# A change to a kernel

A Trainium2 kernel in raw Bass. Each change is traced through the code before it is run; then its result is given, and at the end why.

## The inputs

From the reference program:

~~~python
kernel_name = 'mk_decoder_preln_d1_seqx_r4_f80cf7'
~~~

The reference program's inputs, by name, type and shape:

~~~text
x: float32 [4, 512, 256]
ctx_1024: float32 [4, 512, 256]
L0_attn_w_qkv: float32 [256, 3072]
L0_attn_w_out: float32 [1024, 256]
L0_ffn_w_router: float32 [256, 8]
L0_ffn_w1: float32 [8, 256, 512]
L0_ffn_w3: float32 [8, 256, 512]
L0_ffn_w2: float32 [8, 512, 256]
L0_ffn_sw1: float32 [256, 512]
L0_ffn_sw3: float32 [256, 512]
L0_ffn_sw2: float32 [512, 256]
~~~

## The kernel

This version passes the check below. Parts that the changes do not touch are left out, as marked.

~~~python
from contextlib import ExitStack
import concourse.bass as bass
import concourse.mybir as mybir
from concourse.alu_op_type import AluOpType as ALU
# ... lines 5 to 10 stand in the diff
B, S, D = 4, 512, 256
T = B * S
NT = T // P
QT = S // P
DC = D // P
H = 16
DH = 64
HP = H * DH // P
W = 64
KW = W + P
XD = D // H
XS = 6 * XD
HG = 4
NG = H // HG
# ... lines 25 to 30 stand in the diff
def decoder_layer(nc, x, ctx, w_qkv, w_out, w_router, w1, w3, w2, sw1, sw3, sw2, out):
    with ExitStack() as es:
        def sb(name, shape, dt=F32):
            return es.enter_context(nc.sbuf_tensor(name, shape, dt))
        def sem(name):
            return es.enter_context(nc.semaphore(name))
        ps = es.enter_context(nc.psum_tensor("ps", [P, 8, 512], F32))
# ... lines 38 to 44 stand in the diff
        rstd = sb("rstd", [P, NT])
# ... lines 46 to 92 stand in the diff
        c_loaded = sem("c_loaded")
        stats_ready, mv_ready, var_ready, std_ready = sem("stats_ready"), sem("mv_ready"), sem("var_ready"), sem("std_ready")
        rstd_ready, xn_ready = sem("rstd_ready"), sem("xn_ready")
        turned, xnT_ready = sem("turned"), sem("xnT_ready")
        zeroed, consts_ready = sem("zeroed"), sem("consts_ready")
        hi_ready, rest1_ready, mid_ready, parts_ready = sem("hi_ready"), sem("rest1_ready"), sem("mid_ready"), sem("parts_ready")
        parts_stored = [sem("parts_stored0"), sem("parts_stored1")]
        wqkv_loaded, wo_loaded = sem("wqkv_loaded"), sem("wo_loaded")
        q_filled, k_filled, v_filled = sem("q_filled"), sem("k_filled"), sem("v_filled")
        q_ready, k_ready, v_ready = sem("q_ready"), sem("k_ready"), sem("v_ready")
        scores_filled, max_ready, exp_done = sem("scores_filled"), sem("max_ready"), sem("exp_done")
        rinv_ready, probs_ready = sem("rinv_ready"), sem("probs_ready")
        prT_filled, prT_ready = sem("prT_filled"), sem("prT_ready")
        oT_filled, oT_ready, y_filled = sem("oT_filled"), sem("oT_ready"), sem("y_filled")
        x1_ready = sem("x1_ready")
        split_loaded = [sem(f"split_loaded{g}") for g in range(NG)]
        vp_ready = sem("vp_ready")
        xs_filled = sem("xs_filled")
        nmax_ready, part1_ready, m2_ready = sem("nmax_ready"), sem("part1_ready"), sem("m2_ready")
        m2T_filled, m2T_ready, m_loaded = sem("m2T_filled"), sem("m2T_ready"), sem("m_loaded")
# ... lines 113 to 129 stand in the diff
                for s, v in x_waits(t):
                    dve.wait_ge(s, v)
                nc.vector.bn_stats(stats[:, t, :], xs[:, t, :]).then_inc(stats_ready, 1)
            dve.wait_ge(stats_ready, NT * (n + 1))
            for t in range(NT):
                nc.vector.bn_aggr(mv[:, t, :], stats[:, t, :]).then_inc(mv_ready, 1)
            dve.wait_ge(mv_ready, NT * (n + 1))
            nc.vector.tensor_scalar(rstd[:, :], mv[:, :, 1], EPS, None, ALU.add).then_inc(var_ready, 1)
# ... lines 138 to 140 left out
            for t in range(NT):
# ... lines 142 to 146 left out
        def turn(pe, src, b, c, bank, done):
            for t in range(QT):
                mm = nc.tensor.transpose(ps[:, bank, t * P:(t + 1) * P], src[:, QT * b + t, c * P:(c + 1) * P], ident[:])
# ... lines 150 to 156 left out
        bank_of = {use: RING[n % 3] for n, use in enumerate(order)}
        def bank_left(use, hp, last):
            at = order.index(use)
            if last and order[at - 3][0] in "qkv" and order[at - 3][1] == 0:
                at -= 3
            if at < 3:
                return [(x1_ready, 1 + 2 * B * hp), (v_ready, B * hp + 1)]
            name, b, i = order[at - 3]
# ... lines 165 to 170 stand in the diff
            for b in range(B):
                sp.dma_start(xs[:, QT * b:QT * (b + 1), :], x_in[b]).then_inc(x_loaded[b], 16)
            for c in range(DC):
                sp.dma_start(wqkv[:, c, :, :], wqkv_in[c, :, :, 0, :]).then_inc(wqkv_loaded, 16)
            sp.dma_start(wo[:, :], wo_in[0]).then_inc(wo_loaded, 16)
            sp.dma_start(cs[:, :, :], c_in).then_inc(c_loaded, 16)
            def store_parts(scr, n0):
                for n in range(B * DC):
                    b, c = n // DC, n % DC
# ... lines 180 to 185 stand in the diff
                for c in range(DC):
                    sp.dma_start(wqkv[:, c, :, :], wqkv_in[c, :, :, hp + 1, :]).then_inc(wqkv_loaded, 16)
                sp.wait_ge(y_filled, hp * 2 * B + 2 * B)
                sp.dma_start(wo[:, :], wo_in[hp + 1]).then_inc(wo_loaded, 16)
            store_parts(scr_q, B * DC)
            for i in range(2):
                sp.wait_ge(parts_stored[i], 16 * 3 * B * DC)
            def load_split(b, g):
                hs = slice(HG * g, HG * (g + 1))
                ts = bass.ds(b * S, S)
                for rows, parts, scr, dst in ((0, (0, 1, 2), scr_q, qp), (3 * XD, (0, 1), scr_q, qp), (5 * XD, (0,), scr_q, qp)):
                    n = XD * len(parts)
                    src = scr.rearrange("h i d t -> (i d) h t")[0:n, hs, ts]
                    sp.dma_start(dst[rows:rows + n, hs, :], src).then_inc(split_loaded[g], 16)
                for seg, i in enumerate((0, 0, 0, 1, 1, 2)):
                    src = scr_k[hs, i, :, ts].rearrange("h d t -> d h t")
                    sp.dma_start(kp[XD * seg:XD * (seg + 1), hs, :], src).then_inc(split_loaded[g], 16)
            def load_max(n, g):
# ... lines 204 to 209 stand in the diff
            with sp.Fori(0, B - 1) as b:
                for g in range(NG):
                    n = b * NG + g
# ... lines 213 to 239 stand in the diff
                           allow_small_or_imprecise_dtypes=True).then_inc(consts_ready, 1)
            nc.gpsimd.memset(qa[:], 0.0).then_inc(consts_ready, 1)
            nc.gpsimd.memset(qb[:], 0.0).then_inc(consts_ready, 1)
# ... lines 243 to 249 stand in the diff
            nc.gpsimd.affine_select(out=ident[:], in_=ident[:], compare_op=ALU.not_equal, fill=1.0, base=0,
                                    pattern=[[-1, P]], channel_multiplier=1).then_inc(zeroed, 1)
# ... lines 252 to 264 stand in the diff
                    pool.wait_ge(rinv_ready, n + 1)
                    for t in range(QT):
                        cur = pr[:, b % 2, t, :, W:]
                        inv = rinv[:, b % 2, 2 * t:2 * t + 2].unsqueeze(2).to_broadcast([P, 2, KW])
                        nc.gpsimd.tensor_tensor(cur, cur, inv, ALU.mult).then_inc(probs_ready, 1)
            pool.wait_ge(c_loaded, 16)
            def values(b):
                src = cs[:, bass.ds(b * QT, QT), :].rearrange("p t (h d) -> p t h d", h=H)
                for t in range(QT):
                    nc.gpsimd.tensor_copy(vp[:, t, :, 0:XD], src[:, t]).then_inc(vp_ready, 1)
            values(0)
# ... lines 276 to 281 stand in the diff
            for n in range(B * DC):
                b, c = n // DC, n % DC
                act.wait_ge(turned, n + 1)
                nc.scalar.activation(xnT[:, c, b * S:(b + 1) * S], ps[:, n, :], ACT.Copy).then_inc(xnT_ready, 1)
            def split_scalar(n0, turned0, scale):
                for n in range(B * DC):
                    act.wait_ge(turned, turned0 + n + 1)
                    if n0 + n >= 2:
                        act.wait_ge(parts_stored[n % 2], 48 * ((n0 + n) // 2))
                    nc.scalar.activation(part[:, n % 2, 0, :], ps[:, n, :], ACT.Copy, scale=scale).then_inc(hi_ready, 1)
                    act.wait_ge(rest1_ready, n0 + n + 1)
                    nc.scalar.activation(part[:, n % 2, 1, :], rest[:, n % 2, :], ACT.Copy).then_inc(mid_ready, 1)
# ... lines 294 to 302 left out
            def copy_q(n, b):
                act.wait_ge(q_filled, n + 1)
                bank = bank_of["q", b, 0]
# ... lines 306 to 332 left out
            def cross_group(n, more):
                for u in range(16):
# ... lines 335 to 339 left out
                    if u == 7 and more:
                        copy_mT(n + 1)
                act.wait_ge(pv_done, 4 * n + 4)
                nc.scalar.activation(xoT[:, :], ps[:, 6, :], ACT.Copy).then_inc(xoT_ready, 1)
            with act.Fori(0, B - 1) as b:
                for g in range(NG):
                    cross_group(b * NG + g, True)
            for g in range(NG):
                cross_group((B - 1) * NG + g, g < NG - 1)
            ln_scalar(act, 2)
            for n in range(B * DC):
                b, c = n // DC, n % DC
# ... lines 352 to 370 stand in the diff
            def split_vector(n0, scale):
                for n in range(B * DC):
                    dve.wait_ge(hi_ready, n0 + n + 1)
                    nc.vector.scalar_tensor_tensor(rest[:, n % 2, :], ps[:, n, :], scale, part[:, n % 2, 0, :],
                                                   ALU.mult, ALU.subtract).then_inc(rest1_ready, 1)
                    dve.wait_ge(mid_ready, n0 + n + 1)
                    nc.vector.tensor_tensor(part[:, n % 2, 2, :], rest[:, n % 2, :], part[:, n % 2, 1, :],
                                            ALU.subtract).then_inc(parts_ready, 1)
            split_vector(0, 1.0)
            def copy_kv(n, b):
                for filled, ready, name in ((k_filled, k_ready, "k"), (v_filled, v_ready, "v")):
                    dve.wait_ge(filled, n + 1)
                    dst = kt[:, b % 2, W:] if name == "k" else vv[:, b % 2, :, :].rearrange("p t n -> p (t n)")
# ... lines 384 to 392 left out
            def copy_prT(n, b):
                for t in range(QT):
                    src = ps[:, bank_of["pT", b, t], :].rearrange("p (h k q) -> p h k q", h=2, k=2)
# ... lines 396 to 453 left out
            def cross_group(n, b, g, more):
                if more:
# ... lines 456 to 458 left out
            with dve.Fori(0, B - 1) as b:
                for g in range(NG):
                    cross_group(b * NG + g, b, g, True)
            for g in range(NG):
                cross_group((B - 1) * NG + g, B - 1, g, g < NG - 2)
            ln_vector(dve, 2, lambda t: [(x2_ready, B * NG)] if t == 0 else [])
            steps = [0]
            def then(op):
# ... lines 467 to 524 stand in the diff
                turn(pe, xn, b, c, n, turned)
            pe.wait_ge(c_loaded, 16)
            for n in range(B * DC):
                pe.wait_ge(xnT_ready, n + 1)
                turn(pe, cs, n // DC, n % DC, n, turned)
            def await_bank(use, hp, last):
                for s, v in bank_left(use, hp, last):
                    pe.wait_ge(s, v)
                return ps[:, bank_of[use], :]
            def project(b, hp, last, first=False):
# ... lines 535 to 537 left out
                for s, filled in ((0, q_filled), (1, k_filled), (2, v_filled)):
                    use = ("qkv"[s], b, 0)
                    o = ps[:, bank_of[use], :] if first else await_bank(use, hp, last)
                    if s < 2:
                        for c in range(DC):
                            mm = nc.tensor.matmul(o, wqkv[:, c, s, :], xnT[:, c, b * S:(b + 1) * S], start=(c == 0), stop=(c == DC - 1))
                    else:
                        for t in range(QT):
                            for c in range(DC):
                                k0 = b * S + t * P
                                mm = nc.tensor.matmul(o[:, t * P:(t + 1) * P], xnT[:, c, k0:k0 + P], wqkv[:, c, 2, :],
                                                      start=(c == 0), stop=(c == DC - 1))
                    mm.then_inc(filled, 1)
            def scores(n, b):
                pe.wait_ge(q_ready, 2 * n + 2)
                pe.wait_ge(k_ready, n + 1)
                for t in range(QT):
                    if b >= 1:
                        pe.wait_ge(exp_done, 2 * QT * (n - 1) + 2 * t + 2)
                    for h in range(2):
# ... lines 558 to 560 left out
                        mm = nc.tensor.matmul(o, q, kt[:, b % 2, t * P:t * P + KW], start=False, stop=True)
                    mm.then_inc(scores_filled, 1)
            def attend(n, b, hp, last):
                for t in range(QT):
                    use = ("pT", b, t)
                    pe.wait_ge(probs_ready, QT * n + t + 1)
                    bank = await_bank(use, hp, last)
                    for h in range(2):
                        for k in ((1,) if t == 0 else (0, 1)):
                            o = bank[:, (2 * h + k) * P:(2 * h + k + 1) * P]
                            mm = nc.tensor.transpose(o, pr[:, b % 2, t, h, k * P:(k + 1) * P], ident[:])
# ... lines 572 to 574 left out
                for t in range(QT):
                    w = KW if t < QT - 1 else P
                    for h in range(2):
                        mm = nc.tensor.matmul(ps[h * DH:(h + 1) * DH, 6, t * P:t * P + w], vv[:, b % 2, t, h * DH:(h + 1) * DH],
                                              prT[:, h, t, 0:w], start=(t == 0), stop=(t == QT - 1), skip_group_check=True)
                mm.then_inc(oT_filled, 1)
            def project_out(n, b, hp, last):
                pe.wait_ge(oT_ready, n + 1)
                pe.wait_ge(wo_loaded, 16 * hp + 16)
                for i in range(2):
                    bank = await_bank(("y", b, i), hp, last)
                    for j in range(2):
                        t = 2 * i + j
                        mm = nc.tensor.matmul(bank[:, j * D:(j + 1) * D], oT[:, t * P:(t + 1) * P], wo[:, :],
# ... lines 589 to 610 left out
            def cross_scores(n, g, u):
# ... lines 612 to 615 left out
                for j in range(2):
                    mm = nc.tensor.matmul(ps[:, 2 * (u % 2) + j, :], qp[0:XS, hh, (2 * q2 + j) * P:(2 * q2 + j + 1) * P],
                                          kp[0:XS, hh, :], start=True, stop=True)
                mm.then_inc(xs_filled, 1)
            def turn_max(n, par, left=0):
                pe.wait_ge(m2_ready, n + 1)
                if left:
                    pe.wait_ge(x2_ready, left)
                for t in range(QT):
                    o = ps[0:2 * HG, 7, t * P // 2:(t + 1) * P // 2].bitcast(BF16)
                    src = xm2[:, par, :, :, t].rearrange("p i h -> p (i h)")
                    mm = nc.tensor.transpose(o, src, ident_b[:])
                mm.then_inc(m2T_filled, 1)
            def cross_exp_scores(n, g, u):
# ... lines 630 to 636 stand in the diff
                pe.wait_ge(ex_ready, 16 * n + 4 * k + 4)
                for h in range(HG):
                    mm = nc.tensor.matmul(ps[32 * h:32 * h + 32, 6, :], vp[:, k, HG * g + h, :], ex[:, k % 2, h, :],
                                          start=(k == 0), stop=(k == QT - 1), skip_group_check=True)
                mm.then_inc(pv_done, 1)
            pe.wait_ge(parts_ready, 2 * B * DC)
# ... lines 643 to 647 left out
            def cross_group(n, b, g, more, more_max):
# ... lines 649 to 667 left out
                for t in range(QT):
                    mm = nc.tensor.transpose(ps[:, 7, t * P:(t + 1) * P], xoT[:, t * P:(t + 1) * P], ident[:])
                mm.then_inc(xoN_filled, 1)
            with pe.Fori(0, B - 1) as b:
                for g in range(NG):
                    cross_group(b * NG + g, b, g, True, True)
            for g in range(NG):
                cross_group((B - 1) * NG + g, B - 1, g, g < NG - 2, g < NG - 1)
            for n in range(B * DC):
                b, c = n // DC, n % DC
                pe.wait_ge(xn_ready, 2 * NT + QT * (b + 1))
                turn(pe, xn, b, c, n, turned)
            pe.wait_ge(wr_loaded, 16)
# ... lines 681 to 724 stand in the diff
def kernel(**inputs):
    import numpy as _np
    import concourse.bacc as _bacc
    from concourse import mybir as _mybir
    from concourse.bass_utils import run_bass_kernel_spmd as _run
    nc = _bacc.Bacc("TRN2", target_bir_lowering=False, num_devices=1)
    arrays, args = {}, []
    for name in _INS:
        a = _np.ascontiguousarray(inputs[name])
        arrays[f"in_{name}_dram"] = a
        args.append(nc.dram_tensor(f"in_{name}_dram", a.shape, _mybir.dt.from_np(a.dtype), kind="ExternalInput").ap())
    for i, (shape, dtype) in enumerate(_OUTS):
# ... lines 737 to 741 left out
~~~

## The check

Each version is built for the chip and then run in the instruction-level simulator with its race detector on. The run must end, and the outputs must be finite and agree with the reference within bounds. A version can fail by a data race, a semaphore race, a deadlock, NaN or inf, wrong values, a read of memory that it has not written, or a refusal by the build. The simulator fills memory that was never written with NaN and refuses most reads of bytes that still belong to an earlier tile.

## Change 1, to the kernel above

~~~diff
--- before.py
+++ after.py
@@ -5,6 +5,7 @@
 F32 = mybir.dt.float32
 BF16 = mybir.dt.bfloat16
 U32 = mybir.dt.uint32
+I32 = mybir.dt.int32
 ACT = mybir.ActivationFunctionType
 AXX = mybir.AxisListType.X
 P = 128
@@ -25,6 +26,11 @@
 NE = 8
 F = 512
 FC = F // P
+TOP = 2
+MT = (TOP * T + NE * (P - 1)) // P
+assert MT % 2 == 1
+SLOTS = MT * P
+SHARED_FIRST = 2
 EPS = 1e-5
 MASKED = -3.0e38
 RING = (4, 5, 7)
@@ -38,7 +44,6 @@
         xs = sb("xs", [P, NT, D])
         xn = sb("xn", [P, NT, D])
         xnT = sb("xnT", [P, DC, T])
-        cs = sb("cs", [P, NT, D])
         stats = sb("stats", [P, NT, 6])
         mv = sb("mv", [P, NT, 2])
         std = sb("std", [P, NT])
@@ -46,47 +51,94 @@
         ident = sb("ident", [P, P])
         ident_b = sb("ident_b", [P, P], BF16)
         mask = sb("mask", [P, 2, KW], BF16)
-        wqkv = sb("wqkv", [P, DC, 3, P])
-        wo = sb("wo", [P, D])
-        qa = sb("qa", [P, 2, S])
-        qb = sb("qb", [P, 2, S])
-        kt = sb("kt", [P, 2, W + S])
-        vv = sb("vv", [P, 2, QT, P])
-        pr = sb("pr", [P, 2, QT, 2, 2 * P])
-        prT = sb("prT", [P, 2, QT, KW])
-        oT = sb("oT", [P, S])
+        WREG = NE * DC * F
+        region_a = sb("region_a", [P, 2 * WREG])
+        region_b = sb("region_b", [P, 19200])
+        def planner(region):
+            at = [0]
+            def view(*shape, dt=F32):
+                n = 1
+                for k in shape:
+                    n *= k
+                words = n if dt is F32 else n // 2
+                ap = region[:, at[0]:at[0] + words]
+                at[0] += words
+                assert at[0] <= region.shape[1], (at[0], region.shape)
+                ap = ap if dt is F32 else ap.bitcast(dt)
+                names = "abcd"[:len(shape)]
+                return ap.rearrange(f"p ({' '.join(names)}) -> p {' '.join(names)}", **dict(zip(names[1:], shape[1:])))
+            return view
+        view = planner(region_a)
+        wqkv = view(DC, 3, P)
+        wo = view(D)
+        qa = view(2, S)
+        qb = view(2, S)
+        kt = view(2, W + S)
+        vv = view(2, QT, P)
+        pr = region_a[:, 8192:8192 + 4096].rearrange("p (i t h k) -> p i t h k", i=2, t=QT, h=2)
+        prT = view(2, QT, KW)
+        oT = view(S)
         nmax = sb("nmax", [P, 2, 2 * QT])
         rsum = sb("rsum", [P, 2, 2 * QT])
         rinv = sb("rinv", [P, 2, 2 * QT])
-        part = sb("part", [P, 2, 3, S], BF16)
-        rest = sb("rest", [P, 2, S])
-        qp = sb("qp", [XS + 2, H, S], BF16)
-        kp = sb("kp", [XS + 2, H, S], BF16)
-        vp = sb("vp", [P, QT, H, 32])
-        ex = sb("ex", [P, 2, HG, S])
+        view = planner(region_b)
+        cs = view(NT, D)
+        qp = view(H, S, dt=BF16)
+        kp = view(H, S, dt=BF16)
+        vp = view(QT, H, 32)
+        view_split = planner(region_b)
+        view_split(3 * NT * D + 2048)
+        part = view_split(2, 3, S, dt=BF16)
+        rest = view_split(2, S)
+        ex = view(2, HG, S)
+        xoT = view(S)
         xnm = sb("xnm", [P, 2, HG, QT])
         xm2 = sb("xm2", [P, 2, 2, HG, QT], BF16)
         xmT = sb("xmT", [2 * HG, S], BF16)
-        xoT = sb("xoT", [P, S])
         xr = sb("xr", [P, QT, HG])
         xo = sb("xo", [P, QT, HG, XD])
+        view = planner(region_a)
+        w1s = view(NE, DC * F)
+        w3s = view(NE, DC * F)
+        view = planner(region_b)
+        w2s = view(NE, FC * D)
+        wa = view(DC, F)
+        wb = view(DC, F)
+        wc = view(FC, D)
+        gt = view(2, S)
+        ht = view(2, FC, S)
+        xg, xgT = xn[:, 0:2, :], xn[:, 2:4, :].rearrange("p i (c t) -> p i c t", c=DC)
+        yrow, yg = xn[:, 4:6, :], xn[:, 6:10, :]
+        gs = gt
+        hid = ht[:, 0, 0:2, :]
+        hidT = ht[:, 0, 2:4, :].rearrange("p i (m t) -> p i m t", m=FC)
         wr = sb("wr", [P, DC, NE])
-        wa = sb("wa", [P, 2, DC, F])
-        wb = sb("wb", [P, 2, DC, F])
-        wc = cs[:, 0:2 * FC, :].rearrange("p (e c) d -> p e c d", e=2)
-        gt = prT[:, :, :, :].rearrange("p h t k -> p (h t k)")[:, 0:2 * S].rearrange("p (i s) -> p i s", i=2)
-        ht = pr[:, :, :, :, :].rearrange("p a b c d -> p (a b c d)").rearrange("p (i m s) -> p i m s", i=2, m=FC)
+        lmax = sb("lmax", [P, NT])
         lg = sb("lg", [P, NT, NE])
-        lmax = sb("lmax", [P, NT])
-        pe8 = sb("pe8", [P, NT, NE])
         top = sb("top", [P, NT, 8])
         tix = sb("tix", [P, NT, 8], U32)
-        tixf = sb("tixf", [P, NT, 2])
+        tixf = sb("tixf", [P, NT, TOP])
         gsum = sb("gsum", [P, NT])
-        gate = sb("gate", [P, NT, 2])
+        gate = sb("gate", [P, NT, TOP])
         iota8 = sb("iota8", [P, NE])
-        hot = sb("hot", [P, 2, NT, NE])
-        cw = sb("cw", [P, NT, NE])
+        iota_mt = sb("iota_mt", [1, MT])
+        hot = sb("hot", [P, TOP, NT, NE])
+        sel = sb("sel", [P, NT, NE])
+        before = sb("before", [P, P])
+        ones = sb("ones", [P, P])
+        run = sb("run", [P, 2, 8 + NT, NE])
+        tiles_f = sb("tiles_f", [P, NE])
+        tiles_i = sb("tiles_i", [P, NE], I32)
+        ends = sb("ends", [P, 2, 4 + NE])
+        slot_e = sb("slot_e", [P, NT, NE])
+        slot_f = sb("slot_f", [P, TOP, NT])
+        slot = sb("slot", [P, TOP, NT], U32)
+        owner_e = sb("owner_e", [1, MT, NE - 1])
+        owner_f = sb("owner_f", [1, MT])
+        owner = sb("owner", [1, MT], I32)
+        zrow = sb("zrow", [P, D])
+        xsort = nc.dram_tensor("xsort", (SLOTS, D), F32, kind="Internal").ap()
+        ysort = nc.dram_tensor("ysort", (SLOTS, D), F32, kind="Internal").ap()
         scr_q = nc.dram_tensor("scr_q", (H, 3, XD, T), BF16, kind="Internal").ap()
         scr_k = nc.dram_tensor("scr_k", (H, 3, XD, T), BF16, kind="Internal").ap()
         x_loaded = [sem(f"x_loaded{b}") for b in range(B)]
@@ -113,17 +165,25 @@
         st_filled, ex_ready, pv_done = sem("st_filled"), sem("ex_ready"), sem("pv_done")
         xoT_ready, xoN_filled, xr_ready, xo_ready, x2_ready = sem("xoT_ready"), sem("xoN_filled"), sem("xr_ready"), sem("xo_ready"), sem("x2_ready")
         wr_loaded, logits_filled, route = sem("wr_loaded"), sem("logits_filled"), sem("route")
-        e_ready, exp_e_ready = sem("e_ready"), sem("exp_e_ready")
-        expert_loaded = [sem("expert_loaded0"), sem("expert_loaded1")]
+        e_ready, exp_e_ready, counts_filled, sel_ready = sem("e_ready"), sem("exp_e_ready"), sem("counts_filled"), sem("sel_ready")
+        owner_ready, slots_ready, xsort_zeroed, xsorted = sem("owner_ready"), sem("slots_ready"), sem("xsort_zeroed"), sem("xsorted")
+        w13_loaded, w2_loaded, shared_loaded = sem("w13_loaded"), sem("w2_loaded"), sem("shared_loaded")
         h_filled, silu_ready, h_ready = sem("h_filled"), sem("silu_ready"), sem("h_ready")
         e_filled, e_added, x3_stored = sem("e_filled"), sem("e_added"), sem("x3_stored")
+        rows_loaded = [sem("rows_loaded0"), sem("rows_loaded1")]
+        rowsT_filled, rowsT_ready, g13_filled, g_ready = sem("rowsT_filled"), sem("rowsT_ready"), sem("g13_filled"), sem("g_ready")
+        hid_ready, hidT_filled, hidT_ready, yrow_filled, yrow_ready = sem("hid_ready"), sem("hidT_filled"), sem("hidT_ready"), sem("yrow_filled"), sem("yrow_ready")
+        y_stored = [sem("y_stored0"), sem("y_stored1")]
+        y_gathered = [sem(f"y_gathered{i}") for i in range(4)]
+        combined = sem("combined")
         x_in = x.rearrange("b (t p) d -> b p t d", p=P)
         c_in = ctx.rearrange("b (t p) d -> p (b t) d", p=P)
         y_out = out.rearrange("b (t p) d -> b p t d", p=P)
         wqkv_in = w_qkv.rearrange("(c p) (s h n) -> c p s h n", p=P, s=3, h=HP)
         wo_in = w_out.rearrange("(h p) n -> h p n", p=P)
         w1_in, w3_in = (w.rearrange("e (c p) f -> e p c f", p=P) for w in (w1, w3))
-        w2_in = w2.rearrange("e (c p) d -> e p c d", p=P)
+        w2_in = w2.rearrange("e (c p) d -> p e c d", p=P)
+        xsort_t, ysort_t = (r.rearrange("(j p) d -> j p d", p=P) for r in (xsort, ysort))
         sw1_in, sw3_in, sw2_in = (w.rearrange("(c p) f -> p c f", p=P) for w in (sw1, sw3, sw2))
         def ln_vector(dve, n, x_waits):
             for t in range(NT):
@@ -165,6 +225,14 @@
             n = (hp + 1) * B if name in "qkv" and b == 0 else hp * B + b
             return {"q": [(q_ready, 2 * n + 2)], "k": [(k_ready, n + 1)], "v": [(v_ready, n + 1)],
                     "pT": [(prT_ready, 7 * n + 2 * i + 1)], "y": [(x1_ready, 2 * n + i + 2)]}[name]
+        def slot_steps(eng, step):
+            def two(i, last=False):
+                step(2 * i + 1, 1, True, i)
+                step(2 * i + 2, 0, not last, i)
+            two(0)
+            with eng.Fori(1, MT // 2 - 1) as i:
+                two(i)
+            two(MT // 2 - 1, last=True)
         block = es.enter_context(nc.Block())
         @block.sync
         def _(sp):
@@ -180,6 +248,9 @@
                     sp.wait_ge(parts_ready, n0 + n + 1)
                     for i in range(3):
                         sp.dma_start(scr[c * 8:(c + 1) * 8, i, :, b * S:(b + 1) * S], part[:, n % 2, i, :]).then_inc(parts_stored[n % 2], 16)
+            sp.wait_ge(zeroed, 1)
+            sp.dma_start(xsort.rearrange("(j p) d -> p j d", p=P),
+                         zrow[:, :].unsqueeze(1).to_broadcast([P, MT, D])).then_inc(xsort_zeroed, 16)
             store_parts(scr_k, 0)
             with sp.Fori(0, HP - 1) as hp:
                 sp.wait_ge(v_filled, hp * B + B)
@@ -204,6 +275,9 @@
                 sp.wait_ge(m2T_ready, n + 1)
                 for i in range(2):
                     sp.dma_start(qp[XS + i:XS + i + 1, HG * g:HG * (g + 1), :], xmT[HG * i:HG * (i + 1), :]).then_inc(m_loaded, 16)
+            def load_w13(e, which):
+                dst, src = ((w1s, w1_in), (w3s, w3_in))[which]
+                sp.dma_start(dst[:, bass.ds(e, 1), :].rearrange("p e (c f) -> p (e c) f", c=DC), src[e]).then_inc(w13_loaded, 16)
             for g in range(NG):
                 load_split(0, g)
             load_max(0, 0)
@@ -213,27 +287,43 @@
                     load_max(n + 1, (g + 1) % NG)
                     sp.wait_ge(st_filled, 16 * (n + 1))
                     load_split(b + 1, g)
+                    load_w13(2 * b + g // 2, g % 2)
             for g in range(NG - 1):
                 load_max((B - 1) * NG + g + 1, g + 1)
-            def load_expert(par, s1, s3, s2):
-                for dst, src in ((wa, s1), (wb, s3), (wc, s2)):
-                    sp.dma_start(dst[:, par, :, :], src).then_inc(expert_loaded[par], 16)
+            for e in range(2 * (B - 1), NE):
+                for which in range(2):
+                    load_w13(e, which)
             sp.dma_start(wr[:, :, :], w_router.rearrange("(c p) e -> p c e", p=P)).then_inc(wr_loaded, 16)
-            sp.wait_ge(vp_ready, B * QT)
-            for e in range(2):
-                load_expert(e, w1_in[e], w3_in[e], w2_in[e])
-            with sp.Fori(0, NE // 2 - 1) as i:
-                for j in range(2):
-                    sp.wait_ge(e_filled, 2 * B * (2 * i + j + 1))
-                    load_expert(j, *(w[2 * i + j + 2] for w in (w1_in, w3_in, w2_in)))
-            sp.wait_ge(e_filled, 2 * B * (NE - 1))
-            load_expert(0, sw1_in, sw3_in, sw2_in)
+            sp.wait_ge(x2_ready, B * NG)
+            for dst, src in ((wa, sw1_in), (wb, sw3_in), (wc, sw2_in)):
+                sp.dma_start(dst, src).then_inc(shared_loaded, 16)
+            for e in range(NE):
+                sp.dma_start(w2s[:, e, :].rearrange("p (c d) -> p c d", c=FC), w2_in[:, e]).then_inc(w2_loaded, 16)
+            def load_rows(j, par):
+                sp.dma_start(xg[:, par, :], xsort_t[j]).then_inc(rows_loaded[par], 16)
+            def store_rows(j, par):
+                sp.wait_ge(yrow_ready, j + 1)
+                sp.dma_start(ysort_t[j], yrow[:, par, :]).then_inc(y_stored[par], 16)
+            sp.wait_ge(xsorted, 16 * TOP * NT)
+            load_rows(0, 0)
+            load_rows(1, 1)
+            sp.wait_ge(rowsT_filled, 1)
+            load_rows(2, 0)
+            with sp.Fori(0, (MT - 3) // 2) as i:
+                for k in range(2):
+                    j = 2 * i + k
+                    sp.wait_ge(rowsT_filled, j + 2)
+                    load_rows(j + 3, (k + 1) % 2)
+                    store_rows(j, k)
+            for j in range(MT - 3, MT):
+                store_rows(j, j % 2)
             for b in range(B):
-                sp.wait_ge(e_added, 4 * (B * NE + b + 1))
+                sp.wait_ge(combined, 2 * QT * (b + 1))
                 sp.dma_start(y_out[b], xs[:, QT * b:QT * (b + 1), :]).then_inc(x3_stored, 16)
             sp.wait_ge(x3_stored, 16 * B)
         @block.gpsimd
         def _(pool):
+            nc.gpsimd.memset(zrow[:], 0.0).then_inc(zeroed, 1)
             nc.gpsimd.memset(ident[:], 0.0).then_inc(zeroed, 1)
             nc.gpsimd.memset(mask[:], 0.0).then_inc(zeroed, 1)
             nc.gpsimd.iota(iota8[:], [[1, NE]], base=0, channel_multiplier=0,
@@ -243,7 +333,7 @@
             nc.gpsimd.memset(kt[:], 0.0).then_inc(consts_ready, 1)
             nc.gpsimd.memset(pr[:, :, :, :, 0:W], 0.0).then_inc(consts_ready, 1)
             nc.gpsimd.memset(vp[:], 0.0).then_inc(zeroed, 1)
-            pool.wait_ge(zeroed, 3)
+            pool.wait_ge(zeroed, 4)
             nc.gpsimd.memset(kp[XS:XS + 2, :, :], 1.0).then_inc(consts_ready, 1)
             pool.wait_ge(consts_ready, 6)
             nc.gpsimd.memset(vp[:, :, :, XD:XD + 1], 1.0).then_inc(consts_ready, 1)
@@ -252,13 +342,22 @@
             for v in range(2):
                 nc.gpsimd.affine_select(out=mask[:, v, :], in_=mask[:, v, :], compare_op=ALU.is_ge, fill=MASKED,
                                         base=W, pattern=[[-1, KW]], channel_multiplier=1).then_inc(zeroed, 1)
-            pool.wait_ge(zeroed, 6)
+            pool.wait_ge(zeroed, 7)
             nc.gpsimd.tensor_copy(ident_b[:], ident[:]).then_inc(consts_ready, 1)
             for v in range(2):
                 nc.gpsimd.affine_select(out=mask[:, v, :], in_=mask[:, v, :], compare_op=ALU.is_ge, fill=MASKED,
                                         base=-1, pattern=[[1, KW]], channel_multiplier=-1).then_inc(zeroed, 1)
-            pool.wait_ge(zeroed, 8)
+            pool.wait_ge(zeroed, 9)
             nc.gpsimd.memset(mask[:, 0, 0:W], MASKED).then_inc(consts_ready, 1)
+            nc.gpsimd.memset(before[:], 1.0).then_inc(zeroed, 1)
+            nc.gpsimd.memset(ones[:], 1.0).then_inc(consts_ready, 1)
+            nc.gpsimd.memset(run[:], 0.0).then_inc(consts_ready, 1)
+            nc.gpsimd.memset(ends[:], 0.0).then_inc(consts_ready, 1)
+            nc.gpsimd.iota(iota_mt[:], [[1, MT]], base=0, channel_multiplier=0,
+                           allow_small_or_imprecise_dtypes=True).then_inc(consts_ready, 1)
+            pool.wait_ge(zeroed, 10)
+            nc.gpsimd.affine_select(out=before[:], in_=before[:], compare_op=ALU.is_gt, fill=0.0, base=0,
+                                    pattern=[[1, P]], channel_multiplier=-1).then_inc(consts_ready, 1)
             with pool.Fori(0, HP) as hp:
                 for b in range(B):
                     n = hp * B + b
@@ -276,6 +375,22 @@
             with pool.Fori(1, B) as b:
                 pool.wait_ge(pv_done, NG * QT * b)
                 values(b)
+            pool.wait_ge(slots_ready, 1)
+            pool.wait_ge(xsort_zeroed, 16)
+            pool.wait_ge(xn_ready, 3 * NT)
+            for t in range(NT):
+                for i in range(TOP):
+                    nc.gpsimd.indirect_dma_start(out=xsort, out_offset=bass.IndirectOffsetOnAxis(ap=slot[:, i, t:t + 1], axis=0),
+                                                 in_=xn[:, t, :], in_offset=None).then_inc(xsorted, 16)
+            pool.wait_ge(y_stored[0], 16 * ((MT + 1) // 2))
+            pool.wait_ge(y_stored[1], 16 * (MT // 2))
+            for t in range(NT):
+                for i in range(TOP):
+                    n = TOP * t + i
+                    if n >= 4:
+                        pool.wait_ge(combined, n - 3)
+                    nc.gpsimd.indirect_dma_start(out=yg[:, n % 4, :], out_offset=None, in_=ysort,
+                                                 in_offset=bass.IndirectOffsetOnAxis(ap=slot[:, i, t:t + 1], axis=0)).then_inc(y_gathered[n % 4], 16)
         @block.scalar
         def _(act):
             ln_scalar(act, 0)
@@ -352,19 +467,34 @@
                 act.wait_ge(turned, 3 * B * DC + n + 1)
                 nc.scalar.activation(xnT[:, c, b * S:(b + 1) * S], ps[:, n, :], ACT.Copy).then_inc(xnT_ready, 1)
             act.wait_ge(e_ready, 1)
-            nc.scalar.activation(pe8[:, :, :], lg[:, :, :], ACT.Exp).then_inc(exp_e_ready, 1)
-            def silus(k, b):
+            nc.scalar.activation(lg[:, :, :], lg[:, :, :], ACT.Exp).then_inc(exp_e_ready, 1)
+            def silus(b, prior=0):
                 for m in range(FC):
-                    u = (k * B + b) * FC + m
+                    u = b * FC + m
                     act.wait_ge(h_filled, u + 1)
-                    if m >= 2 or not isinstance(k, int) or k or b:
+                    if u >= 2:
                         act.wait_ge(h_ready, u - 1)
                     nc.scalar.activation(gt[:, m % 2, :], ps[:, 2 * (m % 2), :], ACT.Silu).then_inc(silu_ready, 1)
-            for b in range(B):
-                silus(0, b)
-            with act.Fori(1, NE + 1) as k:
-                for b in range(B):
-                    silus(k, b)
+            for b in range(SHARED_FIRST):
+                silus(b)
+            def copy_rowsT(j, par):
+                act.wait_ge(rowsT_filled, j + 1)
+                nc.scalar.activation(xgT[:, par, :, :].rearrange("p c t -> p (c t)"), ps[:, 4, 0:D], ACT.Copy).then_inc(rowsT_ready, 1)
+            def silu_rows(j, par):
+                act.wait_ge(g13_filled, j + 1)
+                nc.scalar.activation(gs[:, par, :], ps[:, 2 * par, :], ACT.Silu).then_inc(g_ready, 1)
+            def copy_y(j, par, i):
+                act.wait_ge(yrow_filled, j + 1)
+                if not isinstance(i, int) or i > 0:
+                    act.wait_ge(y_stored[par], 16 * i)
+                nc.scalar.activation(yrow[:, par, :], ps[:, 6 + par, 0:D], ACT.Copy).then_inc(yrow_ready, 1)
+            copy_rowsT(0, 0)
+            copy_rowsT(1, 1)
+            silu_rows(0, 0)
+            slot_steps(act, lambda j, par, more, i: (copy_rowsT(j + 1, 1 - par) if more else None, silu_rows(j, par), copy_y(j - 1, 1 - par, i)))
+            copy_y(MT - 1, 0, MT // 2)
+            for b in range(SHARED_FIRST, B):
+                silus(b)
         @block.vector
         def _(dve):
             ln_vector(dve, 0, lambda t: [(x_loaded[t // QT], 16)])
@@ -467,58 +597,90 @@
                 steps[0] += 1
                 op.then_inc(route, 1)
                 dve.wait_ge(route, steps[0])
+            dve.wait_ge(consts_ready, 14)
             dve.wait_ge(logits_filled, 1)
-            logits = ps[:, 0, 0:NT * NE].rearrange("p (t e) -> p t e", e=NE)
+            logits = ps[:, 7, 0:NT * NE].rearrange("p (t e) -> p t e", e=NE)
             then(nc.vector.tensor_reduce(lmax[:, :], logits, AXX, ALU.max))
             nc.vector.tensor_tensor(lg[:, :, :], logits, lmax[:, :].unsqueeze(2).to_broadcast([P, NT, NE]),
                                     ALU.subtract).then_inc(e_ready, 1)
             dve.wait_ge(exp_e_ready, 1)
             for t in range(NT):
-                last = nc.vector.max(top[:, t, :], pe8[:, t, :])
+                last = nc.vector.max(top[:, t, :], lg[:, t, :])
             then(last)
             for t in range(NT):
-                last = nc.vector.max_index(tix[:, t, :], top[:, t, :], pe8[:, t, :])
+                last = nc.vector.max_index(tix[:, t, :], top[:, t, :], lg[:, t, :])
             then(last)
-            then(nc.vector.tensor_copy(tixf[:, :, :], tix[:, :, 0:2]))
+            then(nc.vector.tensor_copy(tixf[:, :, :], tix[:, :, 0:TOP]))
+            for i in range(TOP):
+                last = nc.vector.tensor_tensor(hot[:, i, :, :], iota8[:, :].unsqueeze(1).to_broadcast([P, NT, NE]),
+                                               tixf[:, :, i:i + 1].to_broadcast([P, NT, NE]), ALU.is_equal)
+            then(last)
+            nc.vector.tensor_tensor(sel[:, :, :], hot[:, 0, :, :], hot[:, 1, :, :], ALU.add).then_inc(sel_ready, 1)
             then(nc.vector.tensor_tensor(gsum[:, :], top[:, :, 0], top[:, :, 1], ALU.add))
             then(nc.vector.reciprocal(gsum[:, :], gsum[:, :]))
-            then(nc.vector.tensor_tensor(gate[:, :, :], top[:, :, 0:2], gsum[:, :].unsqueeze(2).to_broadcast([P, NT, 2]), ALU.mult))
-            for i in range(2):
-                then(nc.vector.tensor_tensor(hot[:, i, :, :], iota8[:, :].unsqueeze(1).to_broadcast([P, NT, NE]),
-                                             tixf[:, :, i:i + 1].to_broadcast([P, NT, NE]), ALU.is_equal))
-                then(nc.vector.tensor_tensor(hot[:, i, :, :], hot[:, i, :, :],
-                                             gate[:, :, i:i + 1].to_broadcast([P, NT, NE]), ALU.mult))
-            then(nc.vector.tensor_tensor(cw[:, :, :], hot[:, 0, :, :], hot[:, 1, :, :], ALU.add))
-            def hidden(k, b):
+            then(nc.vector.tensor_tensor(gate[:, :, :], top[:, :, 0:TOP], gsum[:, :].unsqueeze(2).to_broadcast([P, NT, TOP]), ALU.mult))
+            def hidden(b):
                 for m in range(FC):
-                    dve.wait_ge(silu_ready, (k * B + b) * FC + m + 1)
+                    dve.wait_ge(silu_ready, b * FC + m + 1)
                     nc.vector.tensor_tensor(ht[:, b % 2, m, :], gt[:, m % 2, :], ps[:, 2 * (m % 2) + 1, :],
                                             ALU.mult).then_inc(h_ready, 1)
-            def add_expert(k, b, weight):
+            hidden(0)
+            dve.wait_ge(counts_filled, 1)
+            in_tile = ps[:, 6, 0:NT * NE].rearrange("p (t e) -> p t e", e=NE)
+            totals = ps[:, 6, NT * NE:2 * NT * NE].rearrange("p (t e) -> p t e", e=NE)
+            then(nc.vector.tensor_copy(run[:, 0, 8:, :], totals))
+            for k, d in enumerate((1, 2, 4, 8)):
+                then(nc.vector.tensor_tensor(run[:, (k + 1) % 2, 8:, :], run[:, k % 2, 8:, :], run[:, k % 2, 8 - d:8 + NT - d, :], ALU.add))
+            then(nc.vector.tensor_scalar(tiles_f[:, :], run[:, 0, 7 + NT, :], float(P - 1), None, ALU.add))
+            then(nc.vector.tensor_copy(tiles_i[:, :], tiles_f[:, :]))
+            then(nc.vector.tensor_scalar(tiles_i[:, :], tiles_i[:, :], 7, None, ALU.logical_shift_right))
+            then(nc.vector.tensor_copy(ends[:, 0, 4:], tiles_i[:, :]))
+            for k, d in enumerate((1, 2, 4)):
+                then(nc.vector.tensor_tensor(ends[:, (k + 1) % 2, 4:], ends[:, k % 2, 4:], ends[:, k % 2, 4 - d:4 + NE - d], ALU.add))
+            then(nc.vector.tensor_tensor(slot_e[:, :, :], in_tile, run[:, 0, 7:7 + NT, :], ALU.add))
+            then(nc.vector.tensor_scalar(tiles_f[:, :], ends[:, 1, 3:3 + NE], float(P), None, ALU.mult))
+            then(nc.vector.tensor_tensor(slot_e[:, :, :], slot_e[:, :, :], tiles_f[:, :].unsqueeze(1).to_broadcast([P, NT, NE]), ALU.add))
+            for i in range(TOP):
+                last = nc.vector.tensor_tensor(hot[:, i, :, :], hot[:, i, :, :], slot_e[:, :, :], ALU.mult)
+            then(last)
+            then(nc.vector.tensor_reduce(slot_f[:, :, :], hot[:, :, :, :], AXX, ALU.add))
+            nc.vector.tensor_copy(slot[:, :, :], slot_f[:, :, :]).then_inc(slots_ready, 1)
+            then(nc.vector.tensor_tensor(owner_e[:, :, :], iota_mt[:, :].unsqueeze(2).to_broadcast([1, MT, NE - 1]),
+                                         ends[0:1, 1, 4:3 + NE].unsqueeze(1).to_broadcast([1, MT, NE - 1]), ALU.is_ge))
+            then(nc.vector.tensor_reduce(owner_f[:, :], owner_e[:, :, :], AXX, ALU.add))
+            nc.vector.tensor_copy(owner[:, :], owner_f[:, :]).then_inc(owner_ready, 1)
+            def add_shared(b):
                 for i in range(2):
-                    dve.wait_ge(e_filled, 2 * (k * B + b) + i + 1)
-                    for j in range(2):
-                        t = QT * b + 2 * i + j
-                        y = ps[:, 4 + 2 * (b % 2) + i, j * D:(j + 1) * D]
-                        if weight:
-                            nc.vector.scalar_tensor_tensor(xs[:, t, :], y, cw[:, t, bass.ds(k, 1)], xs[:, t, :],
-                                                           ALU.mult, ALU.add).then_inc(e_added, 1)
-                        else:
-                            nc.vector.tensor_tensor(xs[:, t, :], xs[:, t, :], y, ALU.add).then_inc(e_added, 1)
-            with dve.Fori(0, NE) as k:
-                for b in range(B):
-                    hidden(k, b)
-                    if b >= 1:
-                        add_expert(k, b - 1, True)
-                add_expert(k, B - 1, True)
-            for b in range(B):
-                hidden(NE, b)
-                if b >= 1:
-                    add_expert(NE, b - 1, False)
-            add_expert(NE, B - 1, False)
+                    dve.wait_ge(e_filled, 2 * b + i + 1)
+                    two = xs[:, QT * b + 2 * i:QT * b + 2 * i + 2, :].rearrange("p t d -> p (t d)")
+                    nc.vector.tensor_tensor(two, two, ps[:, 4 + 2 * (b % 2) + i, :], ALU.add).then_inc(e_added, 1)
+            for b in range(SHARED_FIRST):
+                if b:
+                    hidden(b)
+                add_shared(b)
+            def hid_rows(j, par):
+                dve.wait_ge(g_ready, j + 1)
+                nc.vector.tensor_tensor(hid[:, par, :], gs[:, par, :], ps[:, 2 * par + 1, :], ALU.mult).then_inc(hid_ready, 1)
+            def copy_hidT(j, par):
+                dve.wait_ge(hidT_filled, j + 1)
+                nc.vector.tensor_copy(hidT[:, par, :, :].rearrange("p m t -> p (m t)"), ps[:, 5, :]).then_inc(hidT_ready, 1)
+            hid_rows(0, 0)
+            slot_steps(dve, lambda j, par, more, i: (copy_hidT(j - 1, 1 - par), hid_rows(j, par)))
+            copy_hidT(MT - 1, (MT - 1) % 2)
+            for b in range(SHARED_FIRST, B):
+                hidden(b)
+                add_shared(b)
+            for t in range(NT):
+                for i in range(TOP):
+                    n = TOP * t + i
+                    dve.wait_ge(y_gathered[n % 4], 16 * (n // 4 + 1))
+                    if i:
+                        dve.wait_ge(combined, n)
+                    nc.vector.scalar_tensor_tensor(xs[:, t, :], yg[:, n % 4, :], gate[:, t, i:i + 1], xs[:, t, :],
+                                                   ALU.mult, ALU.add).then_inc(combined, 1)
         @block.tensor
         def _(pe):
-            pe.wait_ge(zeroed, 6)
+            pe.wait_ge(zeroed, 7)
             for n in range(B * DC):
                 b, c = n // DC, n % DC
                 pe.wait_ge(xn_ready, QT * (b + 1))
@@ -630,7 +792,7 @@
                 k, h = u // HG, u % HG
                 if u >= 2:
                     pe.wait_ge(ex_ready, 16 * n + u - 1)
-                mm = nc.tensor.matmul(ps[:, 4 + u % 2, :], kp[:, HG * g + h, k * P:(k + 1) * P], qp[:, HG * g + h, :],
+                mm = nc.tensor.matmul(ps[:, 4 + u % 2, :], kp[0:XS + 2, HG * g + h, k * P:(k + 1) * P], qp[0:XS + 2, HG * g + h, :],
                                       start=True, stop=True)
                 mm.then_inc(st_filled, 1)
             def cross_values(n, g, k):
@@ -681,44 +843,89 @@
             pe.wait_ge(xnT_ready, 2 * B * DC)
             for t in range(NT):
                 for c in range(DC):
-                    mm = nc.tensor.matmul(ps[:, 0, t * NE:(t + 1) * NE], xnT[:, c, t * P:(t + 1) * P], wr[:, c, :],
+                    mm = nc.tensor.matmul(ps[:, 7, t * NE:(t + 1) * NE], xnT[:, c, t * P:(t + 1) * P], wr[:, c, :],
                                           start=(c == 0), stop=(c == DC - 1))
             mm.then_inc(logits_filled, 1)
-            pe.wait_ge(e_ready, 1)
-            def expert_hidden(k, par, b, started):
+            def shared_hidden(b):
                 for m in range(FC):
-                    u = (k * B + b) * FC + m
-                    if m >= 2 or b or started:
+                    u = b * FC + m
+                    if u >= 2:
                         pe.wait_ge(h_ready, u - 1)
                     for w, bank in ((wa, 2 * (m % 2)), (wb, 2 * (m % 2) + 1)):
                         for c in range(DC):
-                            mm = nc.tensor.matmul(ps[:, bank, :], w[:, par, c, m * P:(m + 1) * P], xnT[:, c, b * S:(b + 1) * S],
+                            mm = nc.tensor.matmul(ps[:, bank, :], w[:, c, m * P:(m + 1) * P], xnT[:, c, b * S:(b + 1) * S],
                                                   start=(c == 0), stop=(c == DC - 1))
                     mm.then_inc(h_filled, 1)
-            def expert_out(k, par, b, started):
-                pe.wait_ge(h_ready, (k * B + b + 1) * FC)
-                if b >= 2 or started:
-                    pe.wait_ge(e_added, 4 * (k * B + b) - 4)
+            def shared_out(b):
+                pe.wait_ge(h_ready, (b + 1) * FC)
+                if b >= 2:
+                    pe.wait_ge(e_added, 2 * b - 2)
                 for i in range(2):
                     for j in range(2):
                         t = 2 * i + j
                         for m in range(FC):
                             mm = nc.tensor.matmul(ps[:, 4 + 2 * (b % 2) + i, j * D:(j + 1) * D], ht[:, b % 2, m, t * P:(t + 1) * P],
-                                                  wc[:, par, m, :], start=(m == 0), stop=(m == FC - 1))
+                                                  wc[:, m, :], start=(m == 0), stop=(m == FC - 1))
                     mm.then_inc(e_filled, 1)
-            def expert(k, par, loads, started):
-                pe.wait_ge(expert_loaded[par], 48 * loads)
-                for b in range(B):
-                    expert_hidden(k, par, b, started)
-                    if b >= 1:
-                        expert_out(k, par, b - 1, started)
-                expert_out(k, par, B - 1, started)
-            expert(0, 0, 1, False)
-            expert(1, 1, 1, True)
-            with pe.Fori(1, NE // 2) as i:
-                for j in range(2):
-                    expert(2 * i + j, j, i + 1, True)
-            expert(NE, 0, NE // 2 + 1, True)
+            pe.wait_ge(shared_loaded, 48)
+            for b in range(SHARED_FIRST):
+                shared_hidden(b)
+                if b == 0:
+                    pe.wait_ge(sel_ready, 1)
+                    pe.wait_ge(consts_ready, 14)
+                    chosen = sel[:, :, :].rearrange("p t e -> p (t e)")
+                    nc.tensor.matmul(ps[:, 6, 0:P], before[:], chosen, start=True, stop=True)
+                    nc.tensor.matmul(ps[:, 6, P:2 * P], ones[:], chosen, start=True, stop=True).then_inc(counts_filled, 1)
+                if b == 1:
+                    pe.wait_ge(slots_ready, 1)
+                shared_out(b)
+            def turn_rows(j, par, loads):
+                pe.wait_ge(rows_loaded[par], 16 * loads)
+                for c in range(DC):
+                    mm = nc.tensor.transpose(ps[:, 4, c * P:(c + 1) * P], xg[:, par, c * P:(c + 1) * P], ident[:])
+                mm.then_inc(rowsT_filled, 1)
+            def rows_hidden(j, par):
+                e = pe.value_load(owner[0:1, bass.ds(j, 1)], min_val=0, max_val=NE - 1)
+                pe.wait_ge(rowsT_ready, j + 1)
+                for w, bank in ((w1s, 2 * par), (w3s, 2 * par + 1)):
+                    we = w[:, bass.ds(e, 1), :].rearrange("p e (c f) -> p (e c) f", c=DC)
+                    for c in range(DC):
+                        mm = nc.tensor.matmul(ps[:, bank, :], xgT[:, par, c, :], we[:, c, :], start=(c == 0), stop=(c == DC - 1))
+                mm.then_inc(g13_filled, 1)
+            def turn_hid(j, par):
+                pe.wait_ge(hid_ready, j + 1)
+                for m in range(FC):
+                    mm = nc.tensor.transpose(ps[:, 5, m * P:(m + 1) * P], hid[:, par, m * P:(m + 1) * P], ident[:])
+                mm.then_inc(hidT_filled, 1)
+            def rows_out(j, par):
+                e = pe.value_load(owner[0:1, bass.ds(j, 1)], min_val=0, max_val=NE - 1)
+                pe.wait_ge(hidT_ready, j + 1)
+                we = w2s[:, bass.ds(e, 1), :].rearrange("p e (m d) -> p (e m) d", m=FC)
+                for m in range(FC):
+                    mm = nc.tensor.matmul(ps[:, 6 + par, 0:D], hidT[:, par, m, :], we[:, m, :], start=(m == 0), stop=(m == FC - 1))
+                mm.then_inc(yrow_filled, 1)
+            pe.wait_ge(owner_ready, 1)
+            pe.wait_ge(w13_loaded, 16 * 2 * NE)
+            pe.wait_ge(w2_loaded, 16 * NE)
+            pe.wait_ge(e_added, 2 * SHARED_FIRST)
+            turn_rows(0, 0, 1)
+            pe.wait_ge(rowsT_ready, 1)
+            turn_rows(1, 1, 1)
+            rows_hidden(0, 0)
+            def slot_step(j, par, more, i):
+                if more:
+                    pe.wait_ge(rowsT_ready, j + 1)
+                    turn_rows(j + 1, 1 - par, i + 2)
+                turn_hid(j - 1, 1 - par)
+                rows_hidden(j, par)
+                rows_out(j - 1, 1 - par)
+            slot_steps(pe, slot_step)
+            turn_hid(MT - 1, (MT - 1) % 2)
+            rows_out(MT - 1, (MT - 1) % 2)
+            pe.wait_ge(yrow_ready, MT)
+            for b in range(SHARED_FIRST, B):
+                shared_hidden(b)
+                shared_out(b)
 _INS = ["x", "ctx_1024", "L0_attn_w_qkv", "L0_attn_w_out", "L0_ffn_w_router", "L0_ffn_w1", "L0_ffn_w3", "L0_ffn_w2",
         "L0_ffn_sw1", "L0_ffn_sw3", "L0_ffn_sw2"]
 _OUTS = [((4, 512, 256), "float32")]
~~~

### Trace

1. Hunks in order.
- Constants: I32, TOP, MT, SLOTS, SHARED_FIRST.
- SBUF: `region_a` and `region_b`, with views for attention, cross attention and expert weights; slot buffers alias `xn`; `xsort` and `ysort` in DRAM.
- New semaphores and `slot_steps`.
- SP: zero `xsort`, load `w1s`/`w3s` inside the cross loop, then shared and w2 weights, row loads and stores.
- Pool: `zrow` and new constants, so the `zeroed` waits shift; scatter and gather.
- ACT, DVE, PE: dense experts become routed row tiles in banks 0 to 7, with shared batches before and after. `kp`/`qp` are sliced to XS+2; logits move to bank 7.

2. Sizes. `region_a` is 16384 words. The attention views run wqkv 768, wo to 1024, qa 2048, qb 3072, kt 4224, vv 5248, prT 6784, oT 7296; pr sits at 8192 to 12288. No view overlaps another. `region_b` is 19200 words: cs 4096, qp 8192, kp 12288, vp 14336, ex 18432, xoT 18944. The split pair takes part 14336 to 15872 and rest to 16896, over ex. The last plan is w2s 8192, wa 9216, wb 10240, wc 11264, gt 12288, ht 16384. Both asserts hold. SBUF bytes: 3 x 16384 + 65536 + 76800 = 191488, plus about 14400 of small tensors, about 205900. The Trainium skill's SBUF page gives about 208 KiB usable, 212992. It fits by about 7 KB.

3. Can ex overwrite part or rest early? ACT writes ex after cross scores. SP issues `load_split` only after `sp.wait_ge(parts_stored[i], 16 * 3 * B * DC)`, and those stores waited on `parts_ready`, which follows the reads of rest. PE's wait on `split_loaded` is in lines left out, but those lines are not altered.

4. Does `load_w13` overwrite attention operands in use? It follows `sp.wait_ge(st_filled, 16 * (n + 1))`. The final readers of wqkv, wo, qa, kt, vv, pr, prT and oT are earlier PE instructions, and matmuls complete in program order. The writers on ACT, DVE and Pool were awaited by PE before those reads. b = 0..2 loads experts 0..5 and the tail 6 and 7: sixteen loads, matching `16 * 2 * NE`.

5. w2s, wa, wb, wc cover cs, qp, kp; ht covers vp and ex. SP loads after `sp.wait_ge(x2_ready, B * NG)`, which follows the last cross output; gt and ht are written later still. `kp[XS:...]` starts at partition 96, and the XS+2 slice keeps unwritten partitions 98 to 127 out of the matmul.

6. Constant counts. `zeroed`: zrow, ident, mask, vp make 4; ident select 5; masks 6, 7, then 8, 9; before 10. `consts_ready`: iota8, qa, qb, kt, pr, kp give 6; vp ones 7, ident_b 8, mask 9, ones 10, run 11, ends 12, iota_mt 13, before 14. The waits 4, 7, 9, 10 and 14 agree.

7. Routing arithmetic. `before[k, m]` is 1 for m > k, so bank 6 holds the count of earlier tokens per tile; `ones` gives totals. The run scan with d = 1, 2, 4, 8 goes 0→1→0→1→0 and ends in buffer 0; row 7 is a zero pad, so `run[:, 0, 7:7 + NT]` is exclusive. Ends, with three steps, finishes in buffer 1, and `3:3 + NE` is exclusive. (total + 127) >> 7 is computed on int32; the DVE scalar page says shifts act on raw bits. Tiles are at most floor(5112/128) = 39 = MT. Owner counts seven comparisons, hence 0..7. Each token has distinct slots.

8. The PE wait on `e_ready` is gone: is bank 7 overwritten while DVE reads logits? `shared_hidden` uses banks 0 to 3 and `shared_out(0)` banks 4 and 5. `shared_out(1)`, banks 6 and 7, follows `pe.wait_ge(slots_ready, 1)`, after both the logits and the in_tile reads.

9. Deadlock in the shared front? DVE does `hidden(0)`, waits `counts_filled`, and raises slots and owner. PE issues counts after `shared_hidden(0)`, which needs only h_ready 1 and 2. DVE reaches `add_shared(0)` after the slots; PE has then issued `shared_out(0)`. u = 6 needs h_ready 5, from `hidden(1)`, which runs next. This moves.

10. Slot loop. `slot_steps` gives j = 1, 2; Fori i = 1..17 gives 3..36; then 37 and 38. `turn_rows(j + 1, 1 - par, i + 2)`: j = 1 loads tile 2 on par 0, second load, 32; j = 36 (i = 17) loads tile 37 on par 1, nineteenth, i + 2 = 19; j = 37 loads tile 38, twentieth. SP loads 0, 1, 2, then j + 3 up to 38; stores 0..35, then 36..38. Load j + 3 waits `rowsT_filled` j + 2, the transpose of tile j + 1 in that buffer, so each semaphore has one load in flight.

11. Progress at j = 1: PE turns tile 2 after rowsT_ready 2, turn_hid(0) after hid_ready 1, rows_hidden(1), then rows_out(0) after hidT_ready 1. DVE does copy_hidT(0), then hid_rows(1). ACT does copy_rowsT(2), silu(1), copy_y(0). SP's store 0 awaits copy_y(0), and load 3 went out before it. No cycle. At j = 38 `more` is False on ACT and PE alike.

12. Bank reuse. Banks 2·par and 2·par + 1 at tile j: turn_hid(j-1) waited hid_ready j, past hid_rows(j-2). Bank 4: rowsT_ready. Bank 5: rows_out(j-2) waited hidT_ready. Bank 6 + par for tile j-1 has no direct wait on copy_y(j-3). Question: is it ordered? turn_rows(j+1) waited rowsT_ready j + 1, and ACT issues copy_rowsT(j) after copy_y(j-3); ACT is strict FIFO. At j = 38, rows_hidden waits rowsT_ready 39, after copy_y(35). The final rows_out(38) follows hid_ready 39, from silu(38), after copy_y(36). All ordered.

13. SBUF reuse. xgT: copy_rowsT(j+1) waits the turn issued after rows_hidden(j-1). hid and hidT are guarded by hidT_filled. yrow: tile 2i waits 16i on `y_stored[0]`, exactly i earlier stores; tile 38 waits 19. The xn aliases start only after `xsorted` 512, since SP's row loads wait on it.

14. Back shared part: `pe.wait_ge(yrow_ready, MT)` frees banks 0 to 7, and hidT_ready covered bank 5. gt and ht reuse follows through silu_ready and h_filled.

15. Scatter and gather. Pool waits slots, zeroing and xn. Scatters write distinct rows, though nothing orders the 32 of them against one another. Gathers wait 16·20 and 16·19; yg reuse waits combined n - 3; the second add waits `combined` n. Output waits 8(b + 1). Totals agree.

16. `value_load` of `owner` follows `owner_ready`. The rearranged dynamic weight slices merge a size-1 dim whose stride is contiguous.

17. No fault emerged. The riskiest new access is the PE write to banks 6 and 7 with only an indirect guard; `pe.wait_ge(rowsT_ready, j + 1)` closes it in the slot steps, and the wait for hid_ready 39 closes it for the final rows_out(38). What remains is the detector's view of the unordered scatters, and the int32 shift in the builder. The forecast is a pass.

Verdict before the run: it passes the check (chance of passing: 77 in 100).

### Result

The version passed the check.

## Why change 1 passed

A near version read memory that it had not written, or went out of bounds:

~~~text
RuntimeError: Attempt to read data for sbuf tensor region_b (id: 17) accessed memory that's partially uninitialized
~~~

From that version to this one:

~~~diff
--- before.py
+++ after.py
@@ -620,4 +620,10 @@
             then(nc.vector.reciprocal(gsum[:, :], gsum[:, :]))
             then(nc.vector.tensor_tensor(gate[:, :, :], top[:, :, 0:TOP], gsum[:, :].unsqueeze(2).to_broadcast([P, NT, TOP]), ALU.mult))
+            def hidden(b):
+                for m in range(FC):
+                    dve.wait_ge(silu_ready, b * FC + m + 1)
+                    nc.vector.tensor_tensor(ht[:, b % 2, m, :], gt[:, m % 2, :], ps[:, 2 * (m % 2) + 1, :],
+                                            ALU.mult).then_inc(h_ready, 1)
+            hidden(0)
             dve.wait_ge(counts_filled, 1)
             in_tile = ps[:, 6, 0:NT * NE].rearrange("p (t e) -> p t e", e=NE)
@@ -644,9 +650,4 @@
             then(nc.vector.tensor_reduce(owner_f[:, :], owner_e[:, :, :], AXX, ALU.add))
             nc.vector.tensor_copy(owner[:, :], owner_f[:, :]).then_inc(owner_ready, 1)
-            def hidden(b):
-                for m in range(FC):
-                    dve.wait_ge(silu_ready, b * FC + m + 1)
-                    nc.vector.tensor_tensor(ht[:, b % 2, m, :], gt[:, m % 2, :], ps[:, 2 * (m % 2) + 1, :],
-                                            ALU.mult).then_inc(h_ready, 1)
             def add_shared(b):
                 for i in range(2):
@@ -655,5 +656,6 @@
                     nc.vector.tensor_tensor(two, two, ps[:, 4 + 2 * (b % 2) + i, :], ALU.add).then_inc(e_added, 1)
             for b in range(SHARED_FIRST):
-                hidden(b)
+                if b:
+                    hidden(b)
                 add_shared(b)
             def hid_rows(j, par):
@@ -791,5 +793,5 @@
                 if u >= 2:
                     pe.wait_ge(ex_ready, 16 * n + u - 1)
-                mm = nc.tensor.matmul(ps[:, 4 + u % 2, :], kp[:, HG * g + h, k * P:(k + 1) * P], qp[:, HG * g + h, :],
+                mm = nc.tensor.matmul(ps[:, 4 + u % 2, :], kp[0:XS + 2, HG * g + h, k * P:(k + 1) * P], qp[0:XS + 2, HG * g + h, :],
                                       start=True, stop=True)
                 mm.then_inc(st_filled, 1)
~~~

`qp` and `kp` used to be tensors of `[XS + 2, H, S]`, so `kp[:, ...]` meant 98 partitions. They are now views of `region_b`, which has 128. With XD = 16 and XS = 96, the split loads fill rows 0 to 95, `load_max` fills `qp` rows 96 and 97, and `memset(kp[XS:XS + 2, :, :], 1.0)` fills `kp` rows 96 and 97. Rows 98 to 127 get nothing before the cross phase.

The near version kept `kp[:, HG * g + h, ...]` and `qp[:, HG * g + h, :]`, so the matmul in `cross_exp_scores` contracts over 128 partitions. Its message, partially uninitialized `region_b`, fits those operands; it names the tensor but not the instruction. The slices `kp[0:XS + 2, ...]` and `qp[0:XS + 2, ...]` restore 98. The rule comes from the check and the message: no read of unwritten memory.

A second protection is `hidden(0)` before `dve.wait_ge(counts_filled, 1)`. PE needs `h_ready` 1 and 2 to finish `shared_hidden(0)`, and only then issues the counts matmul. With every `hidden` call after that wait, DVE and PE would wait on each other. The near version stopped earlier, so that deadlock was not run.

On a chip. No chip run of this version is shown, and a pass in the simulator leaves that open.

The trace in hindsight. The forecast was right. Step 5 decided it: the XS+2 slice "keeps unwritten partitions 98 to 127 out of the matmul", exactly what the near version lacked. Step 9 closed the other danger, since `hidden(0)` supplies `h_ready` 1 and 2 before the counts. The recounts hold: 191488 bytes of large tensors, 39 tiles, constants up to 14, loads 19 and 20. Step 17 ranked the writes of banks 6 and 7 as riskiest, while step 5 held the danger that a run shows. Step 3 leaned on a left-out PE wait and said so. The pass settles the two open doubts for the checker: the unordered scatters and the int32 shift were accepted.

To carry over. When a tensor with fewer partitions becomes a view of a 128-partition region, check every `[:, ...]` of it for rows that nothing writes. When a new cross-engine wait is inserted, check that the work its producer needs is issued before it.
